# Two-layer windowed attention and gated MLP with a recurrent-state mixer

A Trainium2 kernel in raw Bass, and a series of changes to it. Each change is traced through the code, then its result is given.

The kernel handles 4096 tokens as 32 windows of 128 rows and passes through two layers, so 64 units flow through a software pipeline in which iteration `i` projects unit `i`, attends for unit `i - 1` and runs the MLP for unit `i - 2`. A mixer with a carried state runs beside them for the first 32 iterations. The tensor engine does the products and transposes into eight PSUM banks, the scalar and vector engines empty the banks and do the pointwise work, and the Pool engine computes the reciprocal roots. `kT` and `v_loc` have two slots chosen by unit parity, so each window sees its own keys and those of the window before. Each stream and engine has a semaphore wrapped in `Steps`, where `at(name, unit)` is the number of names times the unit number plus the position of the name, and these counts order the engines.

## The inputs

The reference program's inputs, by name, type and shape:

~~~text
L0_attn_x: float32 [1, 4096, 256]
L0_attn_in_ln_w: float32 [256]
L0_attn_in_ln_b: float32 [256]
L0_attn_q_ln_w: float32 [256]
L0_attn_q_ln_b: float32 [256]
L0_attn_k_ln_w: float32 [256]
L0_attn_k_ln_b: float32 [256]
L0_attn_out_ln_w: float32 [256]
L0_attn_out_ln_b: float32 [256]
L0_attn_W_in: float32 [256, 1024]
L0_attn_W_out: float32 [512, 256]
L0_attn_Wq: float32 [256, 512]
L0_attn_bq: float32 [512]
L0_attn_Wk: float32 [256, 512]
L0_attn_bk: float32 [512]
L0_attn_smear_factor: float32 [16]
L0_attn_log_scale: float32 [16]
L0_ffn_wqkv: float32 [2, 256, 1536]
L0_ffn_q_scale: float32 [2, 64]
L0_ffn_k_scale: float32 [2, 64]
L0_ffn_wo: float32 [2, 512, 256]
L0_ffn_ln_g: float32 [2, 256]
L0_ffn_ln_b: float32 [2, 256]
L0_ffn_w1: float32 [2, 256, 1364]
L0_ffn_b1: float32 [2, 1364]
L0_ffn_w2: float32 [2, 682, 256]
L0_ffn_b2: float32 [2, 256]
~~~

## The kernel

This version passes the check below. Parts that the changes do not touch are left out, as marked.

~~~python
from contextlib import ExitStack
import numpy as np
import concourse.bass as bass
from concourse import mybir
F32 = mybir.dt.float32
ALU = mybir.AluOpType
ACT = mybir.ActivationFunctionType
AX_X = mybir.AxisListType.X
P = 128
D = 256
DC = D // P
TOKENS = 4096
NW = TOKENS // P
LAYERS = 2
NORM_ROWS = 10 * DC
UNITS = LAYERS * NW
EPS = 1e-5
MH, MD = 16, 32
ME = MH * MD
MG = ME // P
MR = P // MD
MV = MD + 1
H, HD = 8, 64
E = H * HD
HP = H // 2
QK_SCALE = 8.0
HID = int(D * 4 * 2 / 3)
HC = -(-HID // P)
HIDP = HC * P
TAIL = HID - (HC - 1) * P
ROWS = NORM_ROWS + LAYERS * 2 * HC
MASKED = -1e30
STEP_HEADS = {"a0": (0, 2), "a1": (1, 3), "b0": (4, 6), "b1": (5, 7)}
# ... lines 34 to 81 left out
class Unit:
    def __init__(self, k, c, low):
        self.k, self.c, self.low = k, c, low
        self.parity = c % 2
    def number(self):
        return 2 * self.k + self.c
    def back(self, d):
        return Unit(self.k, self.c - d, self.low - d)
    def exists(self):
        return self.low >= 0
    def turn(self):
        return self.k + self.c // 2
class Steps:
    def __init__(self, sem, names):
        self.sem, self.names, self.next = sem, names.split(), 0
    def done(self, name):
        assert self.names[self.next] == name, (self.names[self.next], name)
        self.next = (self.next + 1) % len(self.names)
        return self.sem
    def at(self, name, unit):
        return len(self.names) * unit.number() + self.names.index(name) + 1
def build(nc, x_d, in_w, in_b, q_w, q_b, k_w, k_b, out_w, out_b, W_in, W_out, Wq, bq, Wk, bk,
          smear, log_scale, wqkv, q_scale, k_scale, wo, ln_g, ln_b, w1, b1, w2, b2,
          table_d, rot_d, table_at, out_d):
    TW = table_d.shape[1]
    x2_d = nc.dram_tensor("x2_between_layers", [TOKENS, D], F32, kind="Internal").ap()
    s_d = nc.dram_tensor("s_between_passes", [TOKENS, D], F32, kind="Internal").ap()
    x_f = x_d.rearrange("a t d -> (a t) d")
    out_f = out_d.rearrange("a t d -> (a t) d")
    with ExitStack() as ctx:
        def sb(name, shape):
            return ctx.enter_context(nc.sbuf_tensor(name, shape, F32))
        def sem(name):
            return ctx.enter_context(nc.semaphore(name))
        table = sb("table", [P, TW])
        def tab(name):
            a, b = table_at[name]
            return table[:, a:b]
# ... lines 120 to 138 left out
        out_w_s = sb("out_w_s", [P, D])
        out_b_s = sb("out_b_s", [P, D])
        cols = sb("cols", [P, ROWS])
        head_scale = sb("head_scale", [P, MH])
        head_eps = sb("head_eps", [P, MH])
        smear_s = sb("smear_s", [P, MG])
        keep_s = sb("keep_s", [P, MG])
        half_neg = sb("half_neg", [P, 16])
        zero_col = sb("zero_col", [P, 1])
        paced = sb("paced", [P, 1])
        x_s = sb("x_s", [P, 2, D])
        xn = sb("xn", [P, 2, D])
        xh = sb("xh", [P, D])
        xhT = sb("xhT", [P, DC, P])
        stats_x = sb("stats_x", [P, 6])
        mv_x = sb("mv_x", [P, 2])
        small_x = sb("small_x", [P, 4])
        mix_work = sb("mix_work", [P, 4 * 4 * P])
        qk = mix_work[:, 0:2 * ME]
# ... lines 158 to 217 left out
        bank = [ctx.enter_context(nc.psum_tensor(f"bank{i}", [P, 512], F32)) for i in range(8)]
# ... lines 219 to 221 left out
        mlp_bank = bank[6:8]
        mix_pe = Steps(sem("mix_pe"), "xt p q k v qt kt kb s0 s1 s2 s3 o0 o1 st0 st1 gt wout")
        mix_act = Steps(sem("mix_act"), "xt tanh exp qt halo kt gt")
        mix_dve = Steps(sem("mix_dve"), "p q gate k max v sum kscale kinv qeps kprev ksmear kdec "
                        "s0 s1 s2 s3 den0 rec0 o0 go0 den1 rec1 o1 go1 st0 st1 "
                        "ystat yaggr yvar yn")
        mix_pool = Steps(sem("mix_pool"), "sub kn qdec kkeep sdec yrstd yw s")
        norm_dve = Steps(sem("norm_dve"), "stat aggr var xn sq var2 xh")
        norm_pool = Steps(sem("norm_pool"), "rstd rstd2")
        proj_pe = Steps(sem("proj_pe"), "xt q k qt kt v")
        proj_act = Steps(sem("proj_act"), "halo xt q k square qt kt v")
        proj_dve = Steps(sem("proj_dve"), "sqsum clip cos rot knorm")
        proj_pool = Steps(sem("proj_pool"), "table other inv")
        att_pe = Steps(sem("att_pe"), "sa0 sa1 sb0 ta0 ta1 sb1 pva tb0 tb1 pvb wo")
        att_act = Steps(sem("att_act"), "ea0 ea1 eb0 ta0 eb1 pva tb0 pvb")
        att_dve = Steps(sem("att_dve"), "sa0 ma0 sa1 ma1 sb0 mb0 ra0 na0 ra1 na1 sb1 mb1 ta1 "
                        "rb0 nb0 rb1 nb1 tb1 x1")
        att_pool = Steps(sem("att_pool"), "x1b")
        mlp_pe = Steps(sem("mlp_pe"), "sh ht g0 a0 ga w2")
        mlp_act = Steps(sem("mlp_act"), "ht g0 ga")
# ... lines 242 to 263 left out
        SMALL_DMAS = 18 + 13
        MIX_W_DMAS = 4
        LAYER_W_DMAS = 7
        POOL_SETUP = 6
        ONCE = Unit(0, 0, 0)
# ... lines 269 to 285 left out
        def norm_cols(n):
            return cols[:, n * DC:(n + 1) * DC]
        def streams(i):
            return (i if i.low < NW else None,
                    i if i.low < UNITS else None,
                    i.back(1) if 1 <= i.low < UNITS + 1 else None,
                    i.back(2) if i.low >= 2 else None)
        @block.sync
        def _(sp):
            sp.dma_start(x_s[:, 0, :], x_f[0:P, :]).then_inc(x_loaded[0], 16)
            sp.dma_start(rot_s[:, 0, :, :].rearrange("p a f -> p (a f)"), rot_d[0:P, :]).then_inc(rot_loaded[0], 16)
            sp.dma_start(table[:, :], table_d).then_inc(table_loaded, 16)
            sp.wait_ge(pads_zeroed, 5)
            vectors = [in_w, in_b, q_w, q_b, k_w, k_b, ln_g[0], ln_b[0], ln_g[1], ln_b[1]]
            for n, v in enumerate(vectors):
                sp.dma_start(rows_in[n * DC:(n + 1) * DC, :], v.rearrange("(c p) -> c p", p=P)).then_inc(small_loaded, 16)
            for l in range(LAYERS):
                for a in range(2):
                    at = NORM_ROWS + (2 * l + a) * HC
                    v = b1[l][a * HID:(a + 1) * HID]
                    full = (HC - 1) * P
                    sp.dma_start(rows_in[at:at + HC - 1, :], v[0:full].rearrange("(m p) -> m p", p=P)).then_inc(small_loaded, 16)
                    sp.dma_start(rows_in[at + HC - 1:at + HC, 0:TAIL], v[full:HID].unsqueeze(0)).then_inc(small_loaded, 16)
            sp.dma_start(win_s[:, :, :], W_in.rearrange("(c p) n -> p c n", p=P)).then_inc(mix_w_loaded, 16)
            sp.dma_start(wq_s[:, :, :], Wq.rearrange("(c p) n -> p c n", p=P)).then_inc(mix_w_loaded, 16)
            sp.dma_start(wk_s[:, :, :], Wk.rearrange("(c p) n -> p c n", p=P)).then_inc(mix_w_loaded, 16)
            sp.dma_start(wout_s[:, :, :], W_out.rearrange("(c p) n -> p c n", p=P)).then_inc(mix_w_loaded, 16)
            def everywhere(v):
                return v.unsqueeze(0).to_broadcast([P, v.shape[0]])
            sp.dma_start(bias_mix[:, 2, :], everywhere(bq)).then_inc(small_loaded, 16)
            sp.dma_start(bias_mix[:, 3, :], everywhere(bk)).then_inc(small_loaded, 16)
            sp.dma_start(out_w_s[:, :], everywhere(out_w)).then_inc(small_loaded, 16)
            sp.dma_start(out_b_s[:, :], everywhere(out_b)).then_inc(small_loaded, 16)
            sp.dma_start(head_scale[:, :], everywhere(log_scale)).then_inc(small_loaded, 16)
            for r in range(MR):
                sp.dma_start(smear_s[r * MD:(r + 1) * MD, :],
                             smear.rearrange("(g r) -> r g", r=MR)[r:r + 1, :].to_broadcast([MD, MG]),
                             allow_slow_non_contiguous=True).then_inc(small_loaded, 16)
            for l in range(LAYERS):
                for n, v in enumerate((q_scale[l], k_scale[l])):
# ... lines 326 to 407 left out
            def root(out, in_, w):
                return pool.tensor_tensor(out, in_, half_neg[:, 0:w], ALU.pow)
# ... lines 410 to 486 left out
            def norm1(n):
                pool.wait_ge(norm_dve.sem, norm_dve.at("var", n))
                root(small_x[:, 1:2], small_x[:, 0:1], 1).then_inc(norm_pool.done("rstd"), 1)
            def norm2(n):
                pool.wait_ge(norm_dve.sem, norm_dve.at("var2", n))
                root(small_x[:, 3:4], small_x[:, 2:3], 1).then_inc(norm_pool.done("rstd2"), 1)
            iterations(pool, body)
        @block.scalar
        def _(act):
            def copy(out, in_):
                return act.activation(out, in_, ACT.Copy)
            act.wait_ge(small_loaded, 16 * SMALL_DMAS)
            act.activation(head_scale[:, :], head_scale[:, :], ACT.Exp).then_inc(setup_act.done("scale"), 1)
            act.activation(smear_s[:, :], smear_s[:, :], ACT.Exp, scale=-1.0).then_inc(setup_act.done("smear"), 1)
            act.wait_ge(setup_pool, POOL_SETUP)
            def exps(step, a):
                s = list(STEP_HEADS).index(step)
                act.wait_ge(att_dve.sem, att_dve.at("m" + step, a))
                for j, h in enumerate(STEP_HEADS[step]):
                    c = 2 * s + j
                    ins = act.activation(prob[:, h, :], prob[:, h, :], ACT.Exp, bias=neg_max[:, c:c + 1],
                                         scale=QK_SCALE, accum_out=row_sum[:, c:c + 1])
                ins.then_inc(att_act.done("e" + step), 1)
            def body(i):
# ... lines 511 to 513 left out
                if proj is not None:
                    act.wait_ge(proj_pe.sem, proj_pe.at("xt", proj))
                    if window(proj).low > 0:
                        copy(xT[:, 1, 0:1], xT[:, 1, P:P + 1]).then_inc(proj_act.done("halo"), 1)
                    else:
                        copy(xT[:, 1, 0:1], zero_col[:, :]).then_inc(proj_act.done("halo"), 1)
                    act.wait_ge(proj_act.sem, proj_act.at("halo", proj))
                    copy(xT[:, :, 1:P + 1], proj_bank[:, 0:D].rearrange("p (c t) -> p c t", c=DC))\
                        .then_inc(proj_act.done("xt"), 1)
                if mix is not None:
                    act.wait_ge(mix_pe.sem, mix_pe.at("xt", mix))
                    copy(xhT[:, :, :], mix_bank[0][:, 0:D].rearrange("p (c t) -> p c t", c=DC))\
                        .then_inc(mix_act.done("xt"), 1)
                if a is not None:
                    exps("a1", a)
                if proj is not None:
                    act.wait_ge(proj_pe.sem, proj_pe.at("q", proj))
                    copy(raw[:, 0:E], proj_bank[:, :]).then_inc(proj_act.done("q"), 1)
                if mix is not None:
                    act.wait_ge(mix_dve.sem, mix_dve.at("p", mix))
# ... lines 534 to 536 left out
                if proj is not None:
                    act.wait_ge(proj_pe.sem, proj_pe.at("k", proj))
                    copy(raw[:, E:2 * E], proj_bank[:, :]).then_inc(proj_act.done("k"), 1)
                    act.wait_ge(proj_act.sem, proj_act.at("k", proj))
                    act.activation(rot[:, :], raw[:, :], ACT.Square).then_inc(proj_act.done("square"), 1)
                if m is not None:
                    act.wait_ge(mlp_pe.sem, mlp_pe.at("ht", m))
# ... lines 544 to 559 left out
                    for j in range(4):
                        ins = act.activation(gel[:, j, :], mlp_bank[0][:, j * P:(j + 1) * P], ACT.Gelu,
                                             bias=bias[:, HC + j:HC + j + 1])
                    ins.then_inc(mlp_act.done("g0"), 1)
                    act.wait_ge(mlp_pe.sem, mlp_pe.at("ga", m))
                    for j in range(4, HC):
                        ins = act.activation(gel[:, j, :], mlp_bank[0][:, (j - 4) * P:(j - 3) * P], ACT.Gelu,
                                             bias=bias[:, HC + j:HC + j + 1])
                    ins.then_inc(mlp_act.done("ga"), 1)
                if mix is not None:
                    act.wait_ge(mix_pe.sem, mix_pe.at("qt", mix))
                    copy(qT_mix[:, :, :], mix_bank[1][:, :].rearrange("p (g i) -> p g i", g=MG))\
                        .then_inc(mix_act.done("qt"), 1)
                if a is not None:
                    act.wait_ge(att_pe.sem, att_pe.at("tb0", a))
                    copy(pT[:, 0, :, :], att_bank[1][:, :].rearrange("p (b i) -> p b i", b=4))\
                        .then_inc(att_act.done("tb0"), 1)
                if mix is not None:
                    act.wait_ge(mix_pe.sem, mix_pe.at("kt", mix))
                    if mix.low > 0:
                        copy(kT_raw[:, :, 0:1], kT_raw[:, :, P:P + 1]).then_inc(mix_act.done("halo"), 1)
                    else:
                        copy(kT_raw[:, :, 0:1], zero_col[:, :].unsqueeze(1).to_broadcast([P, MG, 1]))\
                            .then_inc(mix_act.done("halo"), 1)
                    act.wait_ge(mix_act.sem, mix_act.at("halo", mix))
                    copy(kT_raw[:, :, 1:P + 1], mix_bank[0][:, :].rearrange("p (g i) -> p g i", g=MG))\
                        .then_inc(mix_act.done("kt"), 1)
                if proj is not None:
                    act.wait_ge(proj_pe.sem, proj_pe.at("qt", proj))
                    copy(qT[:, proj.parity, :, :], proj_bank[:, :].rearrange("p (g i) -> p g i", g=HP))\
                        .then_inc(proj_act.done("qt"), 1)
                    act.wait_ge(proj_pe.sem, proj_pe.at("kt", proj))
                    if proj.low == NW:
                        copy(kT[:, :, 1 - proj.parity, :], zero_col[:, :].unsqueeze(1).to_broadcast([P, HP, P]))
                    copy(kT[:, :, proj.parity, :], proj_bank[:, :].rearrange("p (g i) -> p g i", g=HP))\
                        .then_inc(proj_act.done("kt"), 1)
                if a is not None:
                    act.wait_ge(att_pe.sem, att_pe.at("pvb", a))
                    copy(oT[:, 2:4, :], att_bank[0][:, 0:2 * P].rearrange("p (b i) -> p b i", b=2))\
                        .then_inc(att_act.done("pvb"), 1)
                if proj is not None:
                    act.wait_ge(proj_pe.sem, proj_pe.at("v", proj))
                    copy(v_loc[:, proj.parity, :], proj_bank[:, :]).then_inc(proj_act.done("v"), 1)
                if m is not None and layer(m) == 1:
                    act.wait_ge(mlp_dve.sem, mlp_dve.at("x2", m))
                    act.activation(y_tanh, x2[:, :], ACT.Tanh, scale=0.5).then_inc(fin_act.done("tanh"), 1)
                if mix is not None:
                    act.wait_ge(mix_pe.sem, mix_pe.at("gt", mix))
                    copy(goT, mix_bank[0][:, :].rearrange("p (g i) -> p g i", g=MG))\
                        .then_inc(mix_act.done("gt"), 1)
            iterations(act, body)
        @block.vector
        def _(dve):
            spread = rot_other[:, 0:3 * DC * P].rearrange("p (n c t) -> p n c t", n=3, c=DC)
            dve.wait_ge(setup_pe.sem, setup_pe.at("cols", ONCE))
            dve.tensor_copy(cols[:, :], bank[4][:, 0:ROWS]).then_inc(setup_dve.done("cols"), 1)
            dve.wait_ge(setup_dve.sem, setup_dve.at("cols", ONCE))
            for n in range(3):
                ins = dve.tensor_copy(spread[:, n, :, :],
                                      norm_cols(2 * n + 1).unsqueeze(2).to_broadcast([P, DC, P]))
            ins.then_inc(setup_dve.done("spread"), 1)
            def pace():
                dve.memset(paced[:, :], 0.0)
            def norm1(n):
                p = n.parity
                dve.wait_ge(x_loaded[p], 16 * (n.turn() + 1))
                dve.bn_stats(stats_x[:, :], x_s[:, p, :]).then_inc(norm_dve.done("stat"), 1)
                dve.wait_ge(norm_dve.sem, norm_dve.at("stat", n))
                pace()
                dve.bn_aggr(mv_x[:, :], stats_x[:, :]).then_inc(norm_dve.done("aggr"), 1)
                dve.wait_ge(norm_dve.sem, norm_dve.at("aggr", n))
                dve.tensor_scalar(small_x[:, 0:1], mv_x[:, 1:2], EPS, None, ALU.add)\
                   .then_inc(norm_dve.done("var"), 1)
            def norm2(n):
                p = n.parity
                dve.wait_ge(norm_pool.sem, norm_pool.at("rstd", n))
                if n.back(2).exists():
                    dve.wait_ge(att_dve.sem, att_dve.at("x1", n.back(2)))
                dve.tensor_scalar(xn[:, p, :], x_s[:, p, :], mv_x[:, 0:1], small_x[:, 1:2],
                                  ALU.subtract, ALU.mult).then_inc(norm_dve.done("xn"), 1)
                dve.tensor_scalar(small_x[:, 2:3], mv_x[:, 1:2], small_x[:, 1:2], small_x[:, 1:2],
                                  ALU.mult, ALU.mult).then_inc(norm_dve.done("sq"), 1)
                dve.wait_ge(norm_dve.sem, norm_dve.at("sq", n))
                dve.tensor_scalar(small_x[:, 2:3], small_x[:, 2:3], EPS, None, ALU.add)\
                   .then_inc(norm_dve.done("var2"), 1)
            def norm3(n):
                p = n.parity
                dve.wait_ge(norm_pool.sem, norm_pool.at("rstd2", n))
                if n.back(1).exists():
                    dve.wait_ge(mix_pe.sem, mix_pe.at("xt", n.back(1)))
                dve.tensor_scalar(xh[:, :], xn[:, p, :], small_x[:, 3:4], None, ALU.mult)\
                   .then_inc(norm_dve.done("xh"), 1)
            def scores(step, a, b):
                s = list(STEP_HEADS).index(step)
                mask = masks[:, 2 if window(a).low == 0 else a.parity, :]
                dve.wait_ge(att_pe.sem, att_pe.at("s" + step, a))
                pace()
                for j, h in enumerate(STEP_HEADS[step]):
                    c = 2 * s + j
                    ins = dve.tensor_tensor_reduce(prob[:, h, :], b[:, j * 2 * P:(j + 1) * 2 * P], mask,
                                                   inv_norm[:, a.parity, h:h + 1], -3e38, ALU.add, ALU.max,
                                                   row_max[:, c:c + 1])
                ins.then_inc(att_dve.done("s" + step), 1)
                dve.wait_ge(att_dve.sem, att_dve.at("s" + step, a))
                dve.tensor_scalar(neg_max[:, 2 * s:2 * s + 2], row_max[:, 2 * s:2 * s + 2], -QK_SCALE, None,
                                  ALU.mult).then_inc(att_dve.done("m" + step), 1)
            def weigh(step, a):
                s = list(STEP_HEADS).index(step)
                dve.wait_ge(att_act.sem, att_act.at("e" + step, a))
                dve.reciprocal(row_inv[:, 2 * s:2 * s + 2], row_sum[:, 2 * s:2 * s + 2])\
                   .then_inc(att_dve.done("r" + step), 1)
                dve.wait_ge(att_dve.sem, att_dve.at("r" + step, a))
                for j, h in enumerate(STEP_HEADS[step]):
                    c = 2 * s + j
                    ins = dve.tensor_scalar(prob[:, h, :], prob[:, h, :], row_inv[:, c:c + 1], None, ALU.mult)
                ins.then_inc(att_dve.done("n" + step), 1)
            def heads(ap):
                return ap.rearrange("p (h d) -> p h d", d=MD)
# ... lines 678 to 694 left out
            def state_add(mix, g):
                k = str(g // 2)
                b = mix_bank[g // 2][:, 0:2 * MR * MV].rearrange("p (g c) -> p g c", g=2)
                dve.wait_ge(mix_pe.sem, mix_pe.at("st" + k, mix))
                dve.wait_ge(mix_pool.sem, mix_pool.at("sdec", mix))
                for r in range(MR):
                    rows, cols = slice(r * MD, (r + 1) * MD), slice(r * MV, (r + 1) * MV)
                    ins = dve.tensor_tensor(state[rows, g:g + 2, cols], b[rows, :, cols],
                                            state[rows, g:g + 2, cols], ALU.add)
                ins.then_inc(mix_dve.done("st" + k), 1)
            def first_norm():
                norm1(Unit(0, 0, 0))
                norm2(Unit(0, 0, 0))
                norm3(Unit(0, 0, 0))
# ... lines 709 to 739 left out
            dve.wait_ge(setup_dve.sem, setup_dve.at("half", ONCE))
            dve.wait_ge(table_loaded, 16)
            def fold(l):
                at = NORM_ROWS + l * 2 * HC
                dve.wait_ge(setup_pe.sem, setup_pe.at(f"b1_{l}", ONCE))
                dve.tensor_tensor(b1_s[l][:, :], proj_bank[:, 0:2 * HC], cols[:, at:at + 2 * HC], ALU.add)\
                   .then_inc(setup_dve.done(f"b1_{l}"), 1)
                for c in range(DC):
                    ins = dve.tensor_scalar(w1_s[l][:, c, :], w1_s[l][:, c, :],
                                            norm_cols(6 + 2 * l)[:, c:c + 1], None, ALU.mult)
                ins.then_inc(setup_dve.done(f"w1_{l}"), 1)
            def body(i):
# ... lines 752 to 754 left out
                    fold(i.low // 2)
                if a is not None:
                    scores("a0", a, att_bank[0])
                    scores("a1", a, att_bank[1])
                if m is not None:
                    dve.wait_ge(mlp_pe.sem, mlp_pe.at("sh", m))
                    dve.bn_stats(stats_h[:, 0:6], x1[:, m.parity, 0:P])
                    dve.bn_stats(stats_h[:, 6:12], mlp_bank[0][:, 0:P]).then_inc(mlp_dve.done("stat"), 1)
                    dve.wait_ge(mlp_dve.sem, mlp_dve.at("stat", m))
                    pace()
                    dve.bn_aggr(mv_h[:, :], stats_h[:, :]).then_inc(mlp_dve.done("aggr"), 1)
                    dve.wait_ge(mlp_dve.sem, mlp_dve.at("aggr", m))
                    dve.tensor_scalar(small_h[:, 0:1], mv_h[:, 1:2], EPS, None, ALU.add)\
                       .then_inc(mlp_dve.done("var"), 1)
                if a is not None:
                    scores("b0", a, att_bank[2])
                if mix is not None:
                    dve.wait_ge(mix_pe.sem, mix_pe.at("p", mix))
                    dve.tensor_tensor(p_lin, mix_bank[1][:, :], bias_mix[:, 1, :], ALU.add)\
# ... lines 774 to 802 left out
                if u is not None:
                    dve.wait_ge(proj_act.sem, proj_act.at("square", u))
                    dve.tensor_reduce(sq_sum[:, :], rot[:, :].rearrange("p (h d) -> p h d", d=HD), AX_X, ALU.add)\
                       .then_inc(proj_dve.done("sqsum"), 1)
# ... lines 807 to 822 left out
                if u is not None:
                    four = lambda ap: ap.rearrange("p (a h d) -> p a h d", a=2, h=H)
                    dve.wait_ge(proj_pool.sem, proj_pool.at("table", u))
                    dve.tensor_tensor(four(rot[:, :]), four(raw[:, :]),
                                      rot_t[:, 0:2, :, :].rearrange("p a s f -> p a (s f)").unsqueeze(2)
                                      .to_broadcast([P, 2, H, HD]), ALU.mult).then_inc(proj_dve.done("cos"), 1)
                    dve.wait_ge(proj_pool.sem, proj_pool.at("other", u))
                    dve.wait_ge(proj_dve.sem, proj_dve.at("cos", u))
# ... lines 831 to 852 left out
                    dve.tensor_tensor(k_h, k_h, inv_norm[:, u.parity, H:2 * H].unsqueeze(2).to_broadcast([P, H, HD]),
                                      ALU.mult).then_inc(proj_dve.done("knorm"), 1)
                if a is not None:
                    dve.wait_ge(att_pe.sem, att_pe.at("tb1", a))
                    dve.tensor_copy(pT[:, 1, :, :], att_bank[2][:, :].rearrange("p (b i) -> p b i", b=4))\
                       .then_inc(att_dve.done("tb1"), 1)
                if m is not None:
                    dve.wait_ge(mlp_pe.sem, mlp_pe.at("w2", m))
                    dve.wait_ge(att_pool.sem, att_pool.at("x1b", m))
                    if layer(m) == 1:
                        dve.wait_ge(x2_stored, 16 * NW)
                    elif m.back(1).exists():
                        dve.wait_ge(x2_stored, 16 * m.number())
                    dve.tensor_tensor(x2[:, :], mlp_bank[1][:, 0:D], x1b[:, m.parity, :], ALU.add)\
                       .then_inc(mlp_dve.done("x2"), 1)
                if mix is not None:
                    dve.wait_ge(mix_act.sem, mix_act.at("kt", mix))
                    dve.tensor_tensor(kT_prev[:, :].rearrange("p (g i) -> p g i", g=MG), kT_raw[:, :, 0:P],
                                      smear_s[:, :].unsqueeze(2).to_broadcast([P, MG, P]), ALU.mult)\
                       .then_inc(mix_dve.done("kprev"), 1)
                    dve.wait_ge(mix_dve.sem, mix_dve.at("kprev", mix))
# ... lines 874 to 886 left out
                if a is not None:
# ... lines 888 to 890 left out
                    else:
                        res = x_res
                        dve.wait_ge(res_loaded[a.parity], 16 * (window(a).turn() + 1))
                    dve.tensor_tensor(x1[:, a.parity, :], att_bank[1][:, 0:D], res[:, a.parity, :], ALU.add)\
                       .then_inc(att_dve.done("x1"), 1)
# ... lines 896 to 918 left out
                    state_add(mix, 0)
                    state_add(mix, 2)
                if nxt is not None:
                    norm3(nxt)
                if mix is not None:
                    b = mix_bank[1][:, 0:D]
                    dve.wait_ge(mix_pe.sem, mix_pe.at("wout", mix))
                    dve.bn_stats(stats_y[:, :], b).then_inc(mix_dve.done("ystat"), 1)
                    dve.wait_ge(mix_dve.sem, mix_dve.at("ystat", mix))
                    pace()
                    dve.bn_aggr(mv_y[:, :], stats_y[:, :]).then_inc(mix_dve.done("yaggr"), 1)
                    dve.wait_ge(mix_dve.sem, mix_dve.at("yaggr", mix))
                    dve.tensor_scalar(small_y[:, 0:1], mv_y[:, 1:2], EPS, None, ALU.add)\
                       .then_inc(mix_dve.done("yvar"), 1)
                    dve.wait_ge(mix_pool.sem, mix_pool.at("yrstd", mix))
                    dve.tensor_scalar(y_n[:, :], b, mv_y[:, 0:1], small_y[:, 1:2], ALU.subtract, ALU.mult)\
                       .then_inc(mix_dve.done("yn"), 1)
            iterations(dve, body)
        @block.tensor
        def _(pe):
            def mm(out, lhsT, rhs, first, last):
                return pe.matmul(out, lhsT, rhs, start=first, stop=last)
            def transposes(out, parts):
                for j, part in enumerate(parts):
                    ins = pe.transpose(out[:, j * P:(j + 1) * P], part, ident)
                return ins
            spread = rot_other[:, 0:3 * DC * P].rearrange("p (n c t) -> p n c t", n=3, c=DC)
            pe.wait_ge(small_loaded, 16 * SMALL_DMAS)
            pe.wait_ge(table_loaded, 16)
            pe.transpose(bank[4][:, 0:ROWS], rows_in, ident[0:ROWS, 0:ROWS]).then_inc(setup_pe.done("cols"), 1)
            pe.wait_ge(setup_dve.sem, setup_dve.at("spread", ONCE))
# ... lines 950 to 960 left out
            def fold(l):
                pe.wait_ge(layer_w_loaded[l], 16 * LAYER_W_DMAS)
                pe.wait_ge(proj_act.sem, proj_act.at("v", Unit(0, 2 * l, 2 * l)))
                for j in range(2 * HC):
                    for c in range(DC):
                        ins = mm(proj_bank[:, j:j + 1], w1_s[l][:, c, j * P:(j + 1) * P],
                                 norm_cols(7 + 2 * l)[:, c:c + 1], c == 0, c == DC - 1)
                ins.then_inc(setup_pe.done(f"b1_{l}"), 1)
                pe.wait_ge(setup_dve.sem, setup_dve.at(f"w1_{l}", ONCE))
            def att_scores(step, a, b):
                for j, h in enumerate(STEP_HEADS[step]):
                    rows = slice(HD * (h % 2), HD * (h % 2) + HD)
                    ins = mm(b[:, j * 2 * P:(j + 1) * 2 * P], qT[rows, a.parity, h // 2, :],
                             kT[rows, h // 2, :, :].rearrange("p s j -> p (s j)"), True, True)
                ins.then_inc(att_pe.done("s" + step), 1)
            def att_turn(step, a, b):
                pe.wait_ge(att_dve.sem, att_dve.at("n" + step, a))
                parts = [prob[:, h, s * P:(s + 1) * P] for h in STEP_HEADS[step] for s in range(2)]
                transposes(b, parts).then_inc(att_pe.done("t" + step), 1)
            def att_values(half, a, b):
                for s in range(2):
                    for j, h in enumerate(STEP_HEADS[f"{half}{s}"]):
                        out = b[HD * (h % 2):HD * (h % 2) + HD, j * P:(j + 1) * P]
                        for slot in range(2):
                            ins = mm(out, v_loc[:, slot, h * HD:(h + 1) * HD], pT[:, s, 2 * j + slot, :],
                                     slot == 0, slot == 1)
                ins.then_inc(att_pe.done("pv" + half), 1)
            def mix_linear(mix, step, b, w, col):
                for c in range(DC):
                    ins = mm(b[:, :], xhT[:, c, :], w[:, c, col:col + ME], c == 0, c == DC - 1)
                ins.then_inc(mix_pe.done(step), 1)
            def proj_linear(u, step, col):
                w = wqkv_s[layer(u)]
                for c in range(DC):
                    ins = mm(proj_bank[:, :], xT[:, c, 1 - c:1 - c + P], w[:, c, col:col + E], c == 0, c == DC - 1)
                ins.then_inc(proj_pe.done(step), 1)
            def hidden(m, b, at, first, count):
                w = w1_s[layer(m)]
                for j in range(count):
                    for c in range(DC):
                        ins = mm(b[:, (at + j) * P:(at + j + 1) * P], w[:, c, (first + j) * P:(first + j + 1) * P],
                                 hT_n[:, c, :], c == 0, c == DC - 1)
                return ins
            def body(i):
# ... lines 1005 to 1007 left out
                if a is not None:
                    pe.wait_ge(proj_act.sem, proj_act.at("kt", a))
                    if a.back(1).exists():
                        pe.wait_ge(att_act.sem, att_act.at("pvb", a.back(1)))
                        pe.wait_ge(att_dve.sem, att_dve.at("x1", a.back(1)))
                    att_scores("a0", a, att_bank[0])
                    att_scores("a1", a, att_bank[1])
                if u is not None:
                    if layer(u) == 0:
                        pe.wait_ge(norm_dve.sem, norm_dve.at("xn", u))
                        src = xn
                    else:
                        pe.wait_ge(x_loaded[u.parity], 16 * (u.turn() + 1))
                        src = x_s
                    if u.back(1).exists():
                        pe.wait_ge(proj_act.sem, proj_act.at("v", u.back(1)))
                    transposes(proj_bank, [src[:, u.parity, c * P:(c + 1) * P] for c in range(DC)])\
                        .then_inc(proj_pe.done("xt"), 1)
                if m is not None:
                    pe.wait_ge(att_dve.sem, att_dve.at("x1", m))
                    if m.back(1).exists():
                        pe.wait_ge(mlp_dve.sem, mlp_dve.at("ga", m.back(1)))
                    start = window(m).low == 0
                    ins = mm(mlp_bank[0][:, 0:P], tab("shift"), x1[:, m.parity, P:D], True, start)
                    if not start:
                        ins = mm(mlp_bank[0][:, 0:P], tab("carry"), x1[:, 1 - m.parity, P:D], False, True)
                    ins.then_inc(mlp_pe.done("sh"), 1)
                if mix is not None:
# ... lines 1036 to 1038 left out
                    transposes(mix_bank[0], [xh[:, c * P:(c + 1) * P] for c in range(DC)])\
                        .then_inc(mix_pe.done("xt"), 1)
                if a is not None:
                    if a.back(1).exists():
                        pe.wait_ge(att_dve.sem, att_dve.at("tb1", a.back(1)))
                    att_scores("b0", a, att_bank[2])
                if u is not None:
                    if u.low == 0:
                        pe.wait_ge(layer_w_loaded[0], 16 * LAYER_W_DMAS)
                    pe.wait_ge(proj_act.sem, proj_act.at("xt", u))
                    proj_linear(u, "q", 0)
                if mix is not None:
                    pe.wait_ge(mix_act.sem, mix_act.at("xt", mix))
                    if mix.back(1).exists():
                        pe.wait_ge(mix_dve.sem, mix_dve.at("yn", mix.back(1)))
                    mix_linear(mix, "p", mix_bank[1], win_s, ME)
                if u is not None:
                    pe.wait_ge(proj_act.sem, proj_act.at("q", u))
                    proj_linear(u, "k", E)
                if mix is not None:
# ... lines 1059 to 1074 left out
                if mix is not None:
                    pe.wait_ge(mix_dve.sem, mix_dve.at("q", mix))
                    mix_linear(mix, "v", mix_bank[0], win_s, 0)
                if m is not None:
                    pe.wait_ge(mlp_act.sem, mlp_act.at("ht", m))
                    hidden(m, mlp_bank[0], 0, HC, 4).then_inc(mlp_pe.done("g0"), 1)
                if a is not None:
                    pe.wait_ge(att_act.sem, att_act.at("ta0", a))
                    pe.wait_ge(att_dve.sem, att_dve.at("ta1", a))
                    pe.wait_ge(proj_act.sem, proj_act.at("v", a))
                    att_values("a", a, att_bank[0])
                if m is not None:
                    hidden(m, mlp_bank[1], 0, 0, 4).then_inc(mlp_pe.done("a0"), 1)
                    pe.wait_ge(mlp_act.sem, mlp_act.at("g0", m))
                    hidden(m, mlp_bank[0], 0, HC + 4, 2)
                    hidden(m, mlp_bank[0], 2, 4, 2).then_inc(mlp_pe.done("ga"), 1)
                if mix is not None:
                    pe.wait_ge(mix_act.sem, mix_act.at("exp", mix))
                    pe.wait_ge(mix_dve.sem, mix_dve.at("k", mix))
                    transposes(mix_bank[1], [qk[:, g * P:(g + 1) * P] for g in range(MG)])\
                        .then_inc(mix_pe.done("qt"), 1)
                if a is not None:
                    att_turn("b0", a, att_bank[1])
                if mix is not None:
                    pe.wait_ge(mix_pool.sem, mix_pool.at("kn", mix))
                    pe.wait_ge(mix_dve.sem, mix_dve.at("v", mix))
                    transposes(mix_bank[0], [qk[:, ME + g * P:ME + (g + 1) * P] for g in range(MG)])\
                        .then_inc(mix_pe.done("kt"), 1)
                if u is not None:
                    pe.wait_ge(proj_act.sem, proj_act.at("k", u))
                    pe.wait_ge(proj_dve.sem, proj_dve.at("rot", u))
                    transposes(proj_bank, [rot[:, g * P:(g + 1) * P] for g in range(HP)])\
                        .then_inc(proj_pe.done("qt"), 1)
                if a is not None:
                    att_turn("b1", a, att_bank[2])
                if m is not None:
                    pe.wait_ge(mlp_dve.sem, mlp_dve.at("ga", m))
                    for j in range(HC):
                        ins = mm(mlp_bank[1][:, 0:D], hid[:, j, :], w2_s[layer(m)][:, j, :], j == 0, j == HC - 1)
                    ins.then_inc(mlp_pe.done("w2"), 1)
                if u is not None:
                    pe.wait_ge(proj_act.sem, proj_act.at("qt", u))
                    pe.wait_ge(proj_dve.sem, proj_dve.at("knorm", u))
                    transposes(proj_bank, [rot[:, E + g * P:E + (g + 1) * P] for g in range(HP)])\
                        .then_inc(proj_pe.done("kt"), 1)
                if mix is not None:
                    pe.wait_ge(mix_dve.sem, mix_dve.at("ksmear", mix))
                    pe.wait_ge(mix_act.sem, mix_act.at("qt", mix))
                    transposes(mix_bank[1], [kT_mix[:, g, :] for g in range(MG)]).then_inc(mix_pe.done("kb"), 1)
                if a is not None:
                    pe.wait_ge(att_act.sem, att_act.at("tb0", a))
                    pe.wait_ge(att_dve.sem, att_dve.at("tb1", a))
                    pe.wait_ge(att_act.sem, att_act.at("pva", a))
                    att_values("b", a, att_bank[0])
                if u is not None:
                    pe.wait_ge(proj_act.sem, proj_act.at("kt", u))
                    proj_linear(u, "v", 2 * E)
                if mix is not None:
                    free = {0: (mix_act, "kt"), 1: (mix_dve, "kdec"), 2: (mix_dve, "s0"), 3: (mix_dve, "s1")}
                    for r in range(MR):
                        steps, name = free[r]
                        pe.wait_ge(steps.sem, steps.at(name, mix))
                        rows = slice(r * MD, (r + 1) * MD)
                        for g in range(MG):
                            ins = mm(mix_bank[r % 2][:, g * P:(g + 1) * P], kT_mix[rows, g, :], qT_mix[rows, g, :],
                                     True, True)
# ... lines 1141 to 1177 left out
_INS = ["x", "in_ln_w", "in_ln_b", "q_ln_w", "q_ln_b", "k_ln_w", "k_ln_b", "out_ln_w", "out_ln_b",
        "W_in", "W_out", "Wq", "bq", "Wk", "bk", "smear_factor", "log_scale"]
_FFN = ["wqkv", "q_scale", "k_scale", "wo", "ln_g", "ln_b", "w1", "b1", "w2", "b2"]
def kernel(**inputs):
# ... lines 1182 to 1188 left out
    for name, a in named:
        a = np.ascontiguousarray(inputs[name] if a is None else a)
        arrays[f"in_{name}"] = a
        args.append(nc.dram_tensor(f"in_{name}", a.shape, mybir.dt.from_np(a.dtype), kind="ExternalInput").ap())
    out = nc.dram_tensor("out_0", [1, TOKENS, D], F32, kind="ExternalOutput").ap()
# ... lines 1194 to 1197 left out
~~~

## The check

Each version is built for the chip and then run in the instruction-level simulator with its race detector on. The run must end, and the outputs must be finite and agree with the reference within bounds. A version can fail by a data race (a PSUM bank conflict among them), a semaphore race, a deadlock, NaN or inf, wrong values, a read of memory that it has not written, or a refusal by the build. The simulator fills memory that was never written with NaN and refuses most reads of bytes that still belong to an earlier tile.

## Change 1, to the kernel above

~~~diff
--- before.py
+++ after.py
@@ -1081,7 +1081,6 @@
                 if a is not None:
                     pe.wait_ge(att_act.sem, att_act.at("ta0", a))
                     pe.wait_ge(att_dve.sem, att_dve.at("ta1", a))
-                    pe.wait_ge(proj_act.sem, proj_act.at("v", a))
                     att_values("a", a, att_bank[0])
                 if m is not None:
                     hidden(m, mlp_bank[1], 0, 0, 4).then_inc(mlp_pe.done("a0"), 1)
~~~

The change removes the tensor engine's wait on `proj_act` step "v" of unit `a` before `att_values("a", a, att_bank[0])`. Two things are to be checked: whether the copy into `v_loc` for `a` is ordered before that read in the iteration where `u` is `None`, and whether the `u.back(1)` wait before `transposes` orders it in the other iterations.

`u` is `None` while `a` is present only in iteration 64, with `a` unit 63. ScalarE copied that unit into `v_loc` in iteration 63. Ahead of `att_values("a", a, att_bank[0])` the tensor engine still waits for `att_act.at("ta0", a)`, which is 8 * 63 + 4 = 508. Reaching 508 takes in "ea1" of unit 63, increment 506, which `exps("a1", a)` issues in iteration 64, behind the copy. The Trainium skill's page on PSUM states that ScalarE's queue is strict FIFO and that an engine-attached increment fires on completion, so the copy is done when the wait passes.

In iterations 1 to 63 `u.back(1)` is the same unit as `a`, and it exists. The tensor engine waits for `proj_act.at("v", u.back(1))`, 8 * `a.number()` + 8, before `transposes(proj_bank, ...)`. That stands earlier in its program than `att_values("a", ...)`, so the wait for this very copy has already passed. The slot of unit `a - 1` was covered by the same line one iteration sooner.

Verdict: it passes the check.

Result: the version passed the check.

## Change 2, to the kernel above

~~~diff
--- before.py
+++ after.py
@@ -1020,7 +1020,7 @@
                         pe.wait_ge(x_loaded[u.parity], 16 * (u.turn() + 1))
                         src = x_s
                     if u.back(1).exists():
-                        pe.wait_ge(proj_act.sem, proj_act.at("v", u.back(1)))
+                        pe.wait_ge(proj_act.sem, proj_act.at("kt", u.back(1)))
                     transposes(proj_bank, [src[:, u.parity, c * P:(c + 1) * P] for c in range(DC)])\
                         .then_inc(proj_pe.done("xt"), 1)
                 if m is not None:
~~~

The change makes the tensor engine wait on step "kt" instead of "v" of `u.back(1)` in `proj_act` before it transposes into `proj_bank`. Two things are to be checked: whether the copy from `proj_bank` to `v_loc` for `u.back(1)` has finished before `transposes` overwrites the bank where `mix` is `None`, and whether it has where `mix` is present.

In iteration 32 `mix` is `None`, since `i.low < NW` fails. The tensor engine runs `pe.wait_ge(proj_act.sem, proj_act.at("kt", u))`, count 8 * 32 + 7 = 263, and only then `proj_linear(u, "v", 2 * E)` into `proj_bank`. ScalarE then reads the bank into `v_loc`, increment 264. That copy is its last instruction of the iteration: the `Tanh` needs a second-layer `m`, which is unit 30 here, and the `goT` copy needs `mix`. In iteration 33 the changed line again asks for 263, a count that was passed before the "v" matmuls were issued. The other printed waits ahead of `transposes`, on "kt" of unit 32, on "pvb" and "x1" of unit 31 and on `x_loaded`, name no step behind the copy. The transposes can write `proj_bank` while ScalarE is still reading it.

Where `mix` is present, ScalarE issues the `goT` copy, step "gt", behind the `v_loc` copy, so a wait for "gt" would reach past it. The open pair at unit 33 has no such step. The Trainium skill's page on PSUM calls two engines in one bank and quadrant a collision, and the colliding read returns wrong data.

Verdict: it fails with a data race.

Result: the version failed with a data race.

~~~text
PsumBankConflict: PSUM bank conflict (core 0): PE WRITE(bank2) and the earlier Activation READ(bank2) both use PSUM bank 2, partitions 0-31, and nothing orders them: the earlier instruction is Activation instruction #1092 and engine PE is only synchronized with Activation instructions through #1091. Two engines may not access one 2048-byte PSUM bank within the same 32-partition quadrant at the same time, reads included and whether or not their bytes overlap (here partitions 0-127 on Activation and 0-127 on PE): the bank is one single-ported RAM per partition and the hardware does not arbitrate. On trn2 the NEFF runs to completion and NRT reports TRAINIUM_NC_ERROR_TYPE_PSUM_COLLISION (NRT_EXEC_COMPLETED_WITH_ERR, code 1004), a colliding read can return corrupted data and a colliding Activation or DVE write is mostly dropped; measured for every pairing of a PE write, an Activation read or write and a DVE read or write in one block, clean across quadrants and across banks. Order the two with a semaphore wait, or put them on different banks. (neuron-cc's scheduler fences such pairs, in a pass concourse does not run; Tile serializes the accesses to each PSUM bank.)
[cut]
~~~

## Change 3, to the kernel above

~~~diff
--- before.py
+++ after.py
@@ -653,7 +653,6 @@
                 s = list(STEP_HEADS).index(step)
                 mask = masks[:, 2 if window(a).low == 0 else a.parity, :]
                 dve.wait_ge(att_pe.sem, att_pe.at("s" + step, a))
-                pace()
                 for j, h in enumerate(STEP_HEADS[step]):
                     c = 2 * s + j
                     ins = dve.tensor_tensor_reduce(prob[:, h, :], b[:, j * 2 * P:(j + 1) * 2 * P], mask,
@@ -761,7 +760,7 @@
                     dve.bn_stats(stats_h[:, 0:6], x1[:, m.parity, 0:P])
                     dve.bn_stats(stats_h[:, 6:12], mlp_bank[0][:, 0:P]).then_inc(mlp_dve.done("stat"), 1)
                     dve.wait_ge(mlp_dve.sem, mlp_dve.at("stat", m))
-                    pace()
+                    dve.wait_ge(table_loaded, 16)
                     dve.bn_aggr(mv_h[:, :], stats_h[:, :]).then_inc(mlp_dve.done("aggr"), 1)
                     dve.wait_ge(mlp_dve.sem, mlp_dve.at("aggr", m))
                     dve.tensor_scalar(small_h[:, 0:1], mv_h[:, 1:2], EPS, None, ALU.add)\
~~~

The change removes `pace()` from `scores` and replaces it by a wait on `table_loaded` before the `bn_aggr` into `mv_h`. Two things are to be checked: whether every operand of `tensor_tensor_reduce` in `scores`, `inv_norm` included, is complete once the `att_pe` wait passes, and whether both `bn_stats` writes to `stats_h` have landed before `bn_aggr` reads them.

`pace()` is a `memset` of `paced`; it waits for no semaphore. In `scores`, `b` comes from the tensor engine and is complete when `att_pe.at("s" + step, a)` is reached. `inv_norm[:, a.parity, ...]` belongs to unit `a`, which was projected one iteration earlier: the "knorm" multiply already read that parity's `inv_norm`, "kt" transposes waited for "knorm", and `att_scores` waited for `proj_act.at("kt", a)`. No printed vector instruction standing directly before `scores` writes `inv_norm`, `b` or a mask, so the `memset` separated no producer from this consumer. The `prob` rows being overwritten were read by the previous unit's transposes, which complete before these score matmuls in tensor program order.

Of `stats_h`, columns 6 to 11 come from the `bn_stats` that increments "stat", and the wait on that step precedes `bn_aggr`. Columns 0 to 5 come from the instruction before, which the same wait covers. The Trainium skill's page on VectorE names the semaphore as sufficient. `table_loaded` was at 16 in setup, so its wait passes at once.

Verdict: it passes the check.

Result: the version passed the check.
